# Expert phase: the low-half split of the down weights moves from the vector engine to GpSimd, and the split-done semaphore becomes one for up pieces and one for down pieces

A Trainium2 kernel in raw Bass, reviewed for correctness before it was run.

## The reference

~~~python
import numpy as np
import jax
import jax.numpy as jnp
def _softmax(x, axis=-1):
    return jax.nn.softmax(x, axis=axis)
def _gelu(x):
    return jax.nn.gelu(x, approximate=True)
def _silu(x):
    return jax.nn.silu(x)
def _sigmoid(x):
    return jax.nn.sigmoid(x)
def _layernorm(x, axis=-1, eps=1e-05):
    m = jnp.mean(x, axis=axis, keepdims=True)
    v = jnp.var(x, axis=axis, keepdims=True)
    return (x - m) / jnp.sqrt(v + eps)
def _scatter_add(tgt, idx, src, axis=0):
    return tgt.at[idx].add(src)
def _segment_sum(src, seg, n):
    return jax.ops.segment_sum(src, seg, n)
kernel_name = 'mk_seq_postln_d1_jaxref_r4_318cc2'
def setup_inputs(seed: int=0):
    np.random.seed(seed)
    _w = jnp.asarray
    def _L0_attn_setup():
        import jax, jax.numpy as jnp
        import numpy as np
        key = jax.random.key(seed)
        ks = jax.random.split(key, 5)
        B, S, D = (1, 1024, 512)
        H, Dh = (16, 128)
        scale = 1.0 / np.sqrt(D).astype(np.float32)
        return {'x': jax.random.normal(ks[0], (B, S, D), dtype=jnp.float32), 'W_K': jax.random.normal(ks[1], (H, Dh, D), dtype=jnp.float32) * scale, 'W_Q': jax.random.normal(ks[2], (H, Dh, D), dtype=jnp.float32) * scale, 'W_V': jax.random.normal(ks[3], (H, Dh, D), dtype=jnp.float32) * scale, 'W_O': jax.random.normal(ks[4], (D, H * Dh), dtype=jnp.float32) * scale}
    _L0_attn_in = _L0_attn_setup()
    def _L0_ffn_setup():
        import jax, jax.numpy as jnp
        import numpy as np
        B, T = (1, 128)
        DIM = 512
        MOE_INTER = 352
        N_EXPERTS = 64
        TOPK = 6
        N_SHARED = 2
        SHARED_INTER = N_SHARED * MOE_INTER
        CAPACITY = 128
        ROUTE_SCALE = 1.0
        key = jax.random.key(seed)
        ks = jax.random.split(key, 8)
        def w(k, shape, fan_in):
            return jax.random.normal(k, shape, jnp.float32) * fan_in ** (-0.5)
        return {'x': jax.random.normal(ks[0], (B, T, DIM), jnp.float32), 'gate_w': w(ks[1], (N_EXPERTS, DIM), DIM), 'w1': w(ks[2], (N_EXPERTS, MOE_INTER, DIM), DIM), 'w2': w(ks[3], (N_EXPERTS, DIM, MOE_INTER), MOE_INTER), 'w3': w(ks[4], (N_EXPERTS, MOE_INTER, DIM), DIM), 'sw1': w(ks[5], (SHARED_INTER, DIM), DIM), 'sw2': w(ks[6], (DIM, SHARED_INTER), SHARED_INTER), 'sw3': w(ks[7], (SHARED_INTER, DIM), DIM)}
    _L0_ffn_in = _L0_ffn_setup()
    _d = {'L0_attn_x': _L0_attn_in['x'], 'L0_attn_W_K': _L0_attn_in['W_K'], 'L0_attn_W_Q': _L0_attn_in['W_Q'], 'L0_attn_W_V': _L0_attn_in['W_V'], 'L0_attn_W_O': _L0_attn_in['W_O'], 'L0_ffn_gate_w': _L0_ffn_in['gate_w'], 'L0_ffn_w1': _L0_ffn_in['w1'], 'L0_ffn_w2': _L0_ffn_in['w2'], 'L0_ffn_w3': _L0_ffn_in['w3'], 'L0_ffn_sw1': _L0_ffn_in['sw1'], 'L0_ffn_sw2': _L0_ffn_in['sw2'], 'L0_ffn_sw3': _L0_ffn_in['sw3']}
    _x0 = _d['L0_attn_x']
    _d['L0_attn_x'] = jax.random.normal(jax.random.fold_in(jax.random.key(seed), 1), (1, 2048, 512), dtype=_x0.dtype)
    del _x0
    return _d
def reference(L0_attn_x, L0_attn_W_K, L0_attn_W_Q, L0_attn_W_V, L0_attn_W_O, L0_ffn_gate_w, L0_ffn_w1, L0_ffn_w2, L0_ffn_w3, L0_ffn_sw1, L0_ffn_sw2, L0_ffn_sw3):
    def _L0_attn_ref(x, W_K, W_Q, W_V, W_O):
        import jax, jax.numpy as jnp
        import numpy as np
        b, pos, d_model = x.shape
        d_head = W_K.shape[1]
        k = jnp.einsum('ihd,bpd->biph', W_K, x)
        q = jnp.einsum('ihd,bpd->biph', W_Q, x)
        v = jnp.einsum('ihd,bpd->biph', W_V, x)
        scores = jnp.einsum('biph,biqh->biqp', k, q)
        mask = jnp.tril(jnp.ones((pos, pos), dtype=x.dtype))
        masked = scores * mask - jnp.float32(10000000000.0) * (1.0 - mask)
        attn = jax.nn.softmax(masked / jnp.sqrt(jnp.float32(d_head)), axis=-1)
        z = jnp.einsum('biqp,biph->biqh', attn, v)
        z_flat = jnp.transpose(z, (0, 2, 1, 3)).reshape(b, pos, -1)
        out = jnp.einsum('df,bqf->bqd', W_O, z_flat)
        return out
    def _L0_ffn_ref(x, gate_w, w1, w2, w3, sw1, sw2, sw3):
        import jax, jax.numpy as jnp
        import numpy as np
        B, T = (1, 128)
        DIM = 512
        MOE_INTER = 352
        N_EXPERTS = 64
        TOPK = 6
        N_SHARED = 2
        SHARED_INTER = N_SHARED * MOE_INTER
        CAPACITY = 128
        ROUTE_SCALE = 1.0
        Bb, Tt, D = x.shape
        xf = x.reshape(-1, D)
        N = xf.shape[0]
        logits = xf @ gate_w.T
        scores = jax.nn.softmax(logits, axis=-1)
        gate_vals, idx = jax.lax.top_k(scores, TOPK)
        gate_vals = gate_vals * ROUTE_SCALE
        E = gate_w.shape[0]
        fe = idx.reshape(-1)
        ft = jnp.repeat(jnp.arange(N), TOPK)
        onehot = (fe[:, None] == jnp.arange(E)[None, :]).astype(jnp.int32)
        pos = jnp.take_along_axis(jnp.cumsum(onehot, axis=0) - 1, fe[:, None], axis=1)[:, 0]
        keep = pos < CAPACITY
        buf = jnp.full((E, CAPACITY), N, dtype=jnp.int32)
        buf = buf.at[fe, pos].set(ft.astype(jnp.int32), mode='drop')
        xpad = jnp.concatenate([xf, jnp.zeros((1, D), xf.dtype)], axis=0)
        xe = xpad[buf]
        h = jax.nn.silu(jnp.einsum('ecd,eid->eci', xe, w1)) * jnp.einsum('ecd,eid->eci', xe, w3)
        ye = jnp.einsum('eci,edi->ecd', h, w2)
        pc = jnp.minimum(pos, CAPACITY - 1)
        op = ye[fe, pc] * keep[:, None].astype(ye.dtype)
        routed = (op * gate_vals.reshape(-1)[:, None]).reshape(N, TOPK, D).sum(axis=1)
        z = jax.nn.silu(xf @ sw1.T) * (xf @ sw3.T) @ sw2.T
        return (routed + z).reshape(Bb, Tt, D)
    x = L0_attn_x
    x = _layernorm(x + _L0_attn_ref(x, L0_attn_W_K, L0_attn_W_Q, L0_attn_W_V, L0_attn_W_O), axis=-1)
    x = _layernorm(x + _L0_ffn_ref(x, L0_ffn_gate_w, L0_ffn_w1, L0_ffn_w2, L0_ffn_w3, L0_ffn_sw1, L0_ffn_sw2, L0_ffn_sw3), axis=-1)
    return x
_drawn_inputs = setup_inputs
def setup_inputs(seed=0):
    import zlib
    import numpy as np
    out = dict(_drawn_inputs(seed))
    spreads = {}
    factors = {}
    for name, (base, spread) in spreads.items():
        noise = np.random.default_rng([zlib.crc32(name.encode()), seed]).standard_normal(out[name].shape)
        drawn = base * np.exp(spread * noise) if base else spread * noise
        out[name] = jnp.asarray(drawn.astype(out[name].dtype))
    for name, factor in factors.items():
        out[name] = (out[name] * factor).astype(out[name].dtype)
    return out
~~~

## The kernel before

This version passed the check below.

Parts that the change does not touch are left out, as marked.

~~~python
from contextlib import ExitStack
import numpy as np
import concourse.bass as bass
from concourse import mybir
P = 128
F32 = mybir.dt.float32
F32R = mybir.dt.float32r
BF16 = mybir.dt.bfloat16
I32 = mybir.dt.int32
U32 = mybir.dt.uint32
ALU = mybir.AluOpType
ACT = mybir.ActivationFunctionType
AX_X = mybir.AxisListType.X
SEQ, DM, HEADS, DH = 2048, 512, 16, 128
EXPERTS, INTER, TOPK, CAPACITY = 64, 352, 6, 128
SHARED_PARTS = 2
EPS = 1e-5
MASKED = -1.0e10
LOG_LEAST = -87.3365
DT = DM // P
CHUNK = 512
CHUNKS = SEQ // CHUNK
RPC = CHUNK // P
TILES = SEQ // P
PAIRS = HEADS // 2
SCALE = float(1.0 / np.sqrt(np.float32(DH)))
INTER_TILES = [(0, 128), (128, 128), (256, 96)]
SLOTS = EXPERTS * CAPACITY
PASSES = ((0, 0), (0, 1), (1, 0))
def after(i, per, k):
    return i * per + (per + k)
NB = 4
# ... lines 33 to 36 left out
def wait_apart(eng, waited, sem, value):
    eng.wait_ge(sem, value)
    eng.sem_inc(waited, 1)
def attention_plan():
    units = [(h, c) for c in range(CHUNKS) for h in range(2)]
    plan = []
    AHEAD = 2
# ... lines 44 to 89 left out
def attention(nc, xT, x_parts, w_qkv, z_dram, gathered_x):
    plan, units = attention_plan()
    BANKS = 4
    TURNS = 3
# ... lines 94 to 122 left out
    with ExitStack() as ctx:
        def sb(name, shape, dt):
            return ctx.enter_context(nc.sbuf_tensor(name, shape, dt))
        def ps(name, shape, dt=F32):
            return ctx.enter_context(nc.psum_tensor(name, shape, dt))
        def sem(name):
            return ctx.enter_context(nc.semaphore(name))
# ... lines 130 to 210 left out
        @block.gpsimd
        def _(pool):
            nc.gpsimd.memset(zeros[:], 0.0).then_inc(pool_const, 1)
            nc.gpsimd.memset(ident[:], 0.0).then_inc(const_step, 1)
            nc.gpsimd.memset(causal_bf[:], 0.0).then_inc(const_step, 1)
            pool.wait_ge(const_step, 2)
            nc.gpsimd.affine_select(out=ident[:], in_=ident[:], compare_op=ALU.not_equal, fill=1.0,
                                    base=0, pattern=[[-1, P]], channel_multiplier=1).then_inc(pool_const, 1)
# ... lines 219 to 265 left out
        def _(act):
            def split_w(base, pieces=range(DT)):
                for dt in pieces:
                    act.wait_ge(w_in[dt % 2], base * (16 // 2) + (16 * (dt // 2) + 16))
# ... lines 270 to 357 left out
        def _(dve):
# ... lines 359 to 364 left out
            dve.sem_inc(z_done, n_units)
            def split_w(base, pieces=range(DT)):
                for dt in pieces:
                    dve.wait_ge(w_hi_made, base + (dt + 1))
                    nc.vector.tensor_tensor(w_sb[1][:, dt], w_raw[:, dt % 2], w_sb[0][:, dt].bitcast(F32),
                                            ALU.subtract).then_inc(w_split, 1)
            def split_x(c, dt):
                dve.wait_ge(x_hi, x_pieces.index((c, dt)) + 1)
                nc.vector.tensor_tensor(x_place(1, c, dt), x_raw_place(c, dt),
                                        x_place(0, c, dt).bitcast(F32), ALU.subtract).then_inc(x_lo, 1)
            split_w(0, range(2))
            for dt in range(DT):
# ... lines 377 to 379 left out
            def project(i, job):
                dve.wait_ge(proj_hi, after(i, n_proj, proj_at[job] + 1))
                nc.vector.tensor_tensor(proj_dst(1, job), bank[:, job_at[job] % BANKS],
                                        proj_dst(0, job).bitcast(F32), ALU.subtract).then_inc(proj_lo, 1)
            for job in early:
                project(-1, job)
                for c, dt in pieces_after_job[job]:
                    split_x(c, dt)
            with dve.Fori(0, PAIRS) as i:
# ... lines 389 to 428 left out
                for step in plan:
# ... lines 430 to 433 left out
                    if step[0] == "turn":
# ... lines 435 to 437 left out
                        nc.vector.tensor_tensor(pT_sb[1][:, n % TURNS, lo_col:], turned[:, n % TURNS, lo_col:],
                                                pT_sb[0][:, n % TURNS, lo_col:].bitcast(F32),
                                                ALU.subtract).then_inc(turn_lo, 1)
                    if step[0] == "inverse":
                        inverse(*step[1:])
# ... lines 443 to 454 left out
        def _(pe):
# ... lines 456 to 460 left out
            def take(i, n):
# ... lines 462 to 464 left out
                if old[0] == "s":
                    pe.wait_ge(exp_done, after(i, n_exp, exp_at[old] + 1 - back * n_exp))
                elif old[0] == "norm":
                    pe.wait_ge(spread_done, after(i, n_units, unit_at[old[1:]] + 1 - back * n_units))
                else:
                    pe.wait_ge(proj_lo, after(i, n_proj, proj_at[old] + 1 - back * n_proj))
                return bank[:, n % BANKS]
            def project(i, job):
# ... lines 473 to 562 left out
def project_and_route(nc, z_dram, w_o, gate_w, x_rows, x1_dram, x1T_parts, gathered_x, routes):
    slot_of, gate_of = routes
    BIG = 1 << 20
    with ExitStack() as ctx:
        def sb(name, shape, dt=F32):
            return ctx.enter_context(nc.sbuf_tensor(name, shape, dt))
        def ps(name, shape, dt=F32):
            return ctx.enter_context(nc.psum_tensor(name, shape, dt))
        def sem(name):
            return ctx.enter_context(nc.semaphore(name))
        LOOPS = TILES // NB - 2
        GROUP = 2
        LATE = (12, 14)
# ... lines 576 to 650 left out
        LN_STEPS = 9
        CHOOSE_STEPS, GATE_STEPS = 6, 4
        ROUTE_STEPS = CHOOSE_STEPS + GATE_STEPS + 5
        @block.gpsimd
        def _(pool):
            nc.gpsimd.memset(ident[:], 0.0).then_inc(pool_step, 1)
            nc.gpsimd.memset(before_bf[:], 1.0).then_inc(pool_step, 1)
            nc.gpsimd.iota(iota_i[:], pattern=[[1, EXPERTS]], base=0, channel_multiplier=0).then_inc(pool_const, 1)
            pool.wait_ge(pool_step, 2)
            nc.gpsimd.affine_select(out=ident[:], in_=ident[:], compare_op=ALU.not_equal, fill=1.0,
                                    base=0, pattern=[[-1, P]], channel_multiplier=1).then_inc(pool_const, 1)
# ... lines 662 to 665 left out
            with pool.Fori(0, TILES // NB) as i:
                for k in range(NB):
                    wait_apart(pool, waited, placed, done(i, k))
                    for n in range(TOPK):
                        nc.gpsimd.indirect_dma_start(
                            flat, bass.IndirectOffsetOnAxis(ap=slot[:, k % 2, n:n + 1], axis=0), x1[:, k], None,
                            bounds_check=last_slot, oob_is_err=False).then_inc(moved, 16)
                    pool.wait_ge(moved, done(i, k, 16 * TOPK))
                    pool.sem_inc(rows_left, 1)
        @block.sync
# ... lines 676 to 824 left out
        def _(dve):
# ... lines 826 to 836 left out
            def split_wo(g):
                dve.wait_ge(wo_hi, g + 1)
                part = slice(g * GROUP, (g + 1) * GROUP)
                nc.vector.tensor_tensor(wo[1][:, part], wo_raw[:, part], wo[0][:, part].bitcast(F32),
                                        ALU.subtract).then_inc(wo_split, 1)
            def split_z(i, k):
                dve.wait_ge(z_hi, done(i, k))
                nc.vector.tensor_tensor(z[1][:, k % 2], z_raw[:, k % 2], z[0][:, k % 2].bitcast(F32),
                                        ALU.subtract).then_inc(z_lo, 1)
            def normalise(i, k):
                link = chained(ln_chain, i, k, LN_STEPS, 0)
# ... lines 848 to 863 left out
            def split_x1T(i, k):
# ... lines 865 to 867 left out
                nc.vector.tensor_tensor(xT_part[1][:, k % 2].rearrange("p t n -> p (t n)"), t_ps[:],
                                        xT_part[0][:, k % 2].rearrange("p t n -> p (t n)").bitcast(F32),
                                        ALU.subtract).then_inc(t_split, 1)
            def choose(i, k):
                link = chained(route_chain, i, k, ROUTE_STEPS, 0)
# ... lines 873 to 885 left out
                nc.vector.tensor_copy(chosen_bf[:], chosen[:]).then_inc(chosen_ready, 1)
                assert made[route_chain] == CHOOSE_STEPS, made[route_chain]
            def gates(i, k):
                link = chained(route_chain, i, k, ROUTE_STEPS, CHOOSE_STEPS)
# ... lines 890 to 894 left out
                link(nc.vector.tensor_scalar(gate[:], top_e[:, 0:TOPK], small[:, 5:6], None, ALU.mult))
                assert made[route_chain] == CHOOSE_STEPS + GATE_STEPS, made[route_chain]
            def places(i, k):
                link = chained(route_chain, i, k, ROUTE_STEPS, CHOOSE_STEPS + GATE_STEPS)
# ... lines 899 to 915 left out
                link(nc.vector.tensor_tensor(slot[:, k % 2], place[:], full[:], ALU.add))
                dve.sem_inc(placed, 1)
                dve.wait_ge(c_read, done(i, k))
                assert made[route_chain] == ROUTE_STEPS, made[route_chain]
            def step(i, k):
                if exists(i, k - 1):
# ... lines 922 to 942 left out
            for k in range(NB):
                step(0, k)
            with dve.Fori(0, LOOPS) as i:
                for k in range(NB, 2 * NB):
                    step(i, k)
# ... lines 948 to 955 left out
def experts(nc, gathered_x, x1_dram, x1T_parts, w13, w2, s13, s2, y_dram, base_dram):
    with ExitStack() as ctx:
        def sb(name, shape, dt=F32):
            return ctx.enter_context(nc.sbuf_tensor(name, shape, dt))
        def ps(name, shape, dt=F32):
            return ctx.enter_context(nc.psum_tensor(name, shape, dt))
        def sem(name):
            return ctx.enter_context(nc.semaphore(name))
        BODIES = 8
        NE = EXPERTS // BODIES
        NS = TILES * SHARED_PARTS // BODIES
        UNITS = [("s", u // 3) if u % 3 == 2 else ("e", 2 * (u // 3) + u % 3) for u in range(NE + NS)]
        NU = len(UNITS)
        unit_of = {unit: u for u, unit in enumerate(UNITS)}
        PIECES = [(2 * INTER, P)] * DT + [(DM, rows) for _, rows in INTER_TILES]
        NP = len(PIECES)
        IT = len(INTER_TILES)
        UP, DOWN = range(DT), range(DT, NP)
        pieces_of_step = []
        for e in range(0, NE, 2):
            pieces_of_step += [[(e + 1, p) for p in UP[2:]] + [(e, p) for p in DOWN],
                               [(e + 1, p) for p in DOWN] + [(e + 2, p) for p in UP[:2]],
                               [(e + 2, p) for p in UP[2:]] + [(e + 3, p) for p in UP[:2]]]
        pieces = [piece for step in pieces_of_step for piece in step]
        NQ = len(pieces)
        EARLY = [q for q in range(NQ) if pieces[q][0] >= NE]
        assert EARLY == list(range(EARLY[0], NQ)) and len(pieces_of_step) == NU
        SLOTS_RAW = 8
        assert NQ % SLOTS_RAW == 0
        PER_SLOT = 16 * NQ // SLOTS_RAW
        shared_of_step = {0: range(0, DT), 1: range(DT, NP), 3: range(NP, NP + DT), 4: range(NP + DT, 2 * NP)}
        def piece_at(n, p):
            return pieces.index((n, p)) if (n, p) in pieces else pieces.index((n + NE, p)) - NQ
        raw = sb("w_raw4", [P, SLOTS_RAW, 2 * INTER])
        s_raw = sb("s_raw", [P, 2, 2 * INTER])
        up_w = [sb(f"up_{n}", [P, 2, DT, 2 * INTER], F32R) for n in ("hi", "lo")]
        down_w = [sb(f"down_{n}", [P, 2, IT, DM], F32R) for n in ("hi", "lo")]
        s_up = [sb(f"s_up_{n}", [P, SHARED_PARTS, DT, 2 * INTER], F32R) for n in ("hi", "lo")]
        s_down = [sb(f"s_down_{n}", [P, SHARED_PARTS, IT, DM], F32R) for n in ("hi", "lo")]
        rows_in = sb("rows_in", [P, 2, DM])
        eT = [sb(f"eT_{n}", [P, 2, DT * P], F32R) for n in ("hi", "lo")]
        sT = sb("sT", [P, 2, 2, DT * P], F32R)
        act_sb = sb("act_sb", [P, 2, INTER])
        h_sb = sb("h_sb", [P, 2, INTER])
        hT = [sb(f"hT_{n}", [P, 2, IT * P], F32R) for n in ("hi", "lo")]
# ... lines 1001 to 1008 left out
        for u in range(NU):
# ... lines 1010 to 1012 left out
            if u + 1 < NU and UNITS[u + 1][0] == "e":
                tjobs.append(("x", u + 1))
        assert len(tjobs) % 2 == 0 and NU % 2 == 0 and NE % 2 == 0
        NT = len(tjobs)
        t_at = {job: n for n, job in enumerate(tjobs)}
        pool_step = sem("pool_step4")
        pool_const = sem("pool_const4")
        s_in = [sem(f"s_in{n}") for n in range(2)]
        s_hi = sem("s_hi")
        s_lo = sem("s_lo")
        raw_in = [sem(f"raw_in{n}") for n in range(SLOTS_RAW)]
        w_hi = sem("w_hi")
        w_lo = sem("w_lo")
        rows_loaded = [sem(f"rows_loaded{n}") for n in range(2)]
        sT_loaded = [sem(f"sT_loaded{n}") for n in range(2)]
        t_ready = sem("t4_ready")
        t_hi = sem("t4_hi")
        t_lo = sem("t4_lo")
        up_ready = sem("up_ready")
        silu_ready = sem("silu_ready")
        h_ready = sem("h_ready")
        down_ready = sem("down_ready")
        y_read = sem("y_read")
        x1_loaded = [sem(f"x1_loaded{n}") for n in range(2)]
        ys_read = sem("ys_read")
# ... lines 1038 to 1040 left out
        def job_before(n):
            return n == 0
        def dst_of(part, n, p, up, down):
            rows = PIECES[p][1]
            return up[part][:, n, p, :] if p < DT else down[part][0:rows, n, p - DT, :]
        def weights(up_src, down_src, p):
# ... lines 1047 to 1050 left out
            return down_src[:, first:first + rows, :].rearrange("a p n -> (a p) n")
        def raw_of(buffer, slot, p):
            cols, rows = PIECES[p]
            return buffer[0:rows, slot, 0:cols]
        @block.gpsimd
        def _(pool):
            nc.gpsimd.memset(ident[:], 0.0).then_inc(pool_step, 1)
            pool.wait_ge(pool_step, 1)
            nc.gpsimd.affine_select(out=ident[:], in_=ident[:], compare_op=ALU.not_equal, fill=1.0,
                                    base=0, pattern=[[-1, P]], channel_multiplier=1).then_inc(pool_const, 1)
            for k in range(SHARED_PARTS * NP):
                half, p = k // NP, k % NP
                if k >= 2:
                    pool.wait_ge(s_lo, k - 1)
                pool.dma_start(raw_of(s_raw, k % 2, p), weights(s13[half:half + 1], s2[half:half + 1], p)
                               ).then_inc(s_in[k % 2], 16)
        @block.sync
        def _(sp):
            for slot in range(SLOTS_RAW):
                sp.sem_inc(raw_in[slot], PER_SLOT - 16 * len([q for q in EARLY if q % SLOTS_RAW == slot]))
            def load_piece(e, q):
                p = pieces[q][1]
                sp.dma_start(raw_of(raw, q % SLOTS_RAW, p), weights(w13[bass.ds(e, 1)], w2[bass.ds(e, 1)], p)
                             ).then_inc(raw_in[q % SLOTS_RAW], 16)
            def load_rows(i, n):
                back = t_at["x", unit_of["e", (n - 2) % NE]] - (NT if n < 2 else 0)
                sp.wait_ge(t_ready, after(i, NT, back + 1))
                e = (i * NE + n) % EXPERTS if n == NE else i * NE + n
                sp.dma_start(rows_in[:, n % 2], gathered_x[bass.ds(e, 1)].rearrange("a p n -> (a p) n")
                             ).then_inc(rows_loaded[n % 2], 16)
            sp.dma_start(rows_in[:, 0], gathered_x[0]).then_inc(rows_loaded[0], 16)
            for q in EARLY:
                load_piece(pieces[q][0] - NE, q)
            with sp.Fori(0, BODIES) as i:
                for u, (kind, n) in enumerate(UNITS):
                    if u + 1 == NU or UNITS[u + 1][0] == "e":
                        load_rows(i, NE if u + 1 == NU else UNITS[u + 1][1])
                    if kind == "s" and n % 2 == 0:
                        s = n // 2
                        back = unit_of["s", (2 * s - 3) % NS] - (NU if s < 2 else 0)
                        sp.wait_ge(up_ready, after(i, NU, back + 1))
                        for part in range(2):
                            sp.dma_start(sT[:, s % 2, part].bitcast(F32),
                                         x1T_parts[bass.ds(i * (NS // 2) + s, 1), part].rearrange("a p n -> (a p) n")
                                         ).then_inc(sT_loaded[s % 2], 16)
                        sp.wait_ge(ys_stored[s % 2], after(i, 16 * NS // 4, 16 * (s // 2)))
                        t = i * (NS // 2) + s
                        sp.dma_start(ys_sb[:, s % 2], x1_dram[bass.ds(t * P, P)]).then_inc(x1_loaded[s % 2], 16)
                    for piece in pieces_of_step[u]:
                        q = pieces.index(piece)
                        sp.wait_ge(w_lo, after(i, NQ, q - SLOTS_RAW + 1))
                        load_piece((i * NE + piece[0]) % EXPERTS if piece[0] >= NE else i * NE + piece[0], q)
            for slot in range(SLOTS_RAW):
                sp.wait_ge(raw_in[slot], PER_SLOT * (BODIES + 1))
            sp.wait_ge(rows_loaded[0], 16 * (EXPERTS // 2 + 1))
        @block.scalar
        def _(act):
            act.sem_inc(w_hi, NQ - len(EARLY))
            act.sem_inc(y_read, NE)
            for n in range(2):
                act.sem_inc(y_stored[n], 16 * NE // 2)
                act.sem_inc(ys_stored[n], 16 * NS // 4)
            def split_piece(i, q):
                n, p = pieces[q]
                back = unit_of["e", (n - 2) % NE] - (NU if n < 2 else 0)
                act.wait_ge(up_ready if p < DT else down_ready, after(i, NU, back + 1))
                act.wait_ge(raw_in[q % SLOTS_RAW], after(i, PER_SLOT, 16 * (q // SLOTS_RAW) + 16))
                nc.scalar.activation(dst_of(0, n % 2, p, up_w, down_w), raw_of(raw, q % SLOTS_RAW, p),
                                     ACT.Copy).then_inc(w_hi, 1)
            def split_shared(k):
                half, p = k // NP, k % NP
                act.wait_ge(s_in[k % 2], 16 * (k // 2) + 16)
                nc.scalar.activation(dst_of(0, half, p, s_up, s_down), raw_of(s_raw, k % 2, p),
                                     ACT.Copy).then_inc(s_hi, 1)
            def turned(i, job):
# ... lines 1126 to 1128 left out
                if job[0] == "x":
                    e = UNITS[u][1]
                    back = unit_of["e", (e - 2) % NE] - (NU if e < 2 else 0)
                    act.wait_ge(up_ready, after(i, NU, back + 1))
                    nc.scalar.activation(eT[0][:, e % 2], t_ps[:, n % 2], ACT.Copy).then_inc(t_hi, 1)
                else:
# ... lines 1135 to 1137 left out
                    nc.scalar.activation(hT[0][0:96, u % 2, 2 * P:3 * P], t_ps[0:96, n % 2, 2 * P:3 * P],
                                         ACT.Copy).then_inc(t_hi, 1)
            def result(i, u, wrapped):
                kind, n = UNITS[u]
                if kind == "s" and n % 2 == 0:
                    return
                if kind == "e":
                    act.wait_ge(down_ready, after(i, NU, u + 1 - (NU if wrapped else 0)))
                    per = 16 * NE // 2
                    act.wait_ge(y_stored[n % 2], after(i, per, 16 * (n // 2) - (per if wrapped else 0)))
                    nc.scalar.activation(y_sb[:, n % 2], y_ps[:], ACT.Copy).then_inc(y_read, 1)
                    act.wait_ge(y_read, after(i, NE, n + 1 - (NE if wrapped else 0)))
                    e = i * NE + (n - (NE if wrapped else 0))
                    act.dma_start(y_dram[bass.ds(e, 1)].rearrange("a p n -> (a p) n"), y_sb[:, n % 2]
                                  ).then_inc(y_stored[n % 2], 16)
                else:
                    s = n // 2
                    act.wait_ge(ys_read, after(i, NS // 2, s + 1 - (NS // 2 if wrapped else 0)))
                    t = i * (NS // 2) + (s - (NS // 2 if wrapped else 0))
                    act.dma_start(base_dram[bass.ds(t * P, P)], ys_sb[:, s % 2]).then_inc(ys_stored[s % 2], 16)
            def body(i, first):
                for u, (kind, n) in enumerate(UNITS):
                    if not (first and u == 0):
                        turned(i, ("h", (u - 1) % NU))
                    if u == 0 and kind == "e":
                        turned(i, ("x", 0))
                    if first and u == 0:
                        for q in EARLY[DT:]:
                            split_piece(-1, q)
                    if not (first and u < 2):
                        result(i, (u - 2) % NU, u < 2)
                    mine = [pieces.index(piece) for piece in pieces_of_step[u]]
                    for q in mine[:3]:
                        split_piece(i, q)
                    act.wait_ge(up_ready, after(i, NU, u + 1))
                    act.wait_ge(h_ready, after(i, NU, u - 1))
# ... lines 1174 to 1176 left out
                    for q in mine[3:]:
                        split_piece(i, q)
                    if first:
                        for k in shared_of_step.get(u, ()):
                            split_shared(k)
            for q in EARLY[:DT]:
                split_piece(-1, q)
            body(0, True)
            with act.Fori(1, BODIES) as i:
                body(i, False)
            turned(BODIES, ("h", NU - 1))
            result(BODIES, NU - 2, True)
            result(BODIES, NU - 1, True)
            for n in range(2):
                act.wait_ge(y_stored[n], (16 * NE // 2) * (BODIES + 1))
                act.wait_ge(ys_stored[n], (16 * NS // 4) * (BODIES + 1))
        @block.vector
        def _(dve):
            dve.sem_inc(w_lo, NQ - len(EARLY))
            dve.sem_inc(t_lo, NT)
            dve.sem_inc(h_ready, NU)
            dve.sem_inc(ys_read, NS // 2)
            def shared_result(i, u, wrapped):
                kind, n = UNITS[u]
                if kind == "e" or n % 2 == 0:
                    return
                s = n // 2
                per = 16 * NS // 4
                back = per if wrapped else 0
                dve.wait_ge(down_ready, after(i, NU, u + 1 - (NU if wrapped else 0)))
                dve.wait_ge(x1_loaded[s % 2], i * per + (16 * (s // 2) + 16 - back))
                nc.vector.tensor_tensor(ys_sb[:, s % 2], ys_ps[:], ys_sb[:, s % 2], ALU.add).then_inc(ys_read, 1)
            def split_piece(i, q):
                n, p = pieces[q]
                dve.wait_ge(w_hi, after(i, NQ, q + 1))
                nc.vector.tensor_tensor(dst_of(1, n % 2, p, up_w, down_w), raw_of(raw, q % SLOTS_RAW, p),
                                        dst_of(0, n % 2, p, up_w, down_w).bitcast(F32),
                                        ALU.subtract).then_inc(w_lo, 1)
            def split_shared(k):
                half, p = k // NP, k % NP
                dve.wait_ge(s_hi, k + 1)
                nc.vector.tensor_tensor(dst_of(1, half, p, s_up, s_down), raw_of(s_raw, k % 2, p),
                                        dst_of(0, half, p, s_up, s_down).bitcast(F32),
                                        ALU.subtract).then_inc(s_lo, 1)
            def turned(i, job):
                n = t_at[job]
                dve.wait_ge(t_hi, i * NT + n)
                u = job[1]
                if job[0] == "x":
                    e = UNITS[u][1]
                    nc.vector.tensor_tensor(eT[1][:, e % 2], t_ps[:, n % 2], eT[0][:, e % 2].bitcast(F32),
                                            ALU.subtract).then_inc(t_lo, 1)
                else:
                    nc.vector.tensor_tensor(hT[1][:, u % 2, 0:2 * P], t_ps[:, n % 2, 0:2 * P],
                                            hT[0][:, u % 2, 0:2 * P].bitcast(F32), ALU.subtract)
                    nc.vector.tensor_tensor(hT[1][0:96, u % 2, 2 * P:3 * P], t_ps[0:96, n % 2, 2 * P:3 * P],
                                            hT[0][0:96, u % 2, 2 * P:3 * P].bitcast(F32),
                                            ALU.subtract).then_inc(t_lo, 1)
            def body(i, first):
                for u, (kind, n) in enumerate(UNITS):
                    if not (first and u == 0):
                        turned(i, ("h", (u - 1) % NU))
                    if u == 0 and kind == "e":
                        turned(i, ("x", 0))
                    if first and u == 0:
                        for q in EARLY[DT:]:
                            split_piece(-1, q)
                    if not (first and u < 2):
                        shared_result(i, (u - 2) % NU, u < 2)
                    mine = [pieces.index(piece) for piece in pieces_of_step[u]]
                    for q in mine[:3]:
                        split_piece(i, q)
                    dve.wait_ge(silu_ready, i * NU + (u + 1))
                    job = t_at["h", (u - 2) % NU]
                    if u >= 2:
                        dve.wait_ge(t_ready, after(i, NT, job + 1))
                    elif u == 1:
                        dve.wait_ge(t_ready, after(i, NT, 1))
                    else:
                        dve.wait_ge(t_ready, after(i, NT, t_at["h", NU - 2] + 1 - NT))
                    nc.vector.tensor_tensor(h_sb[:, u % 2], act_sb[:, u % 2], h_ps[:, u % 2, 1, 0:INTER],
                                            ALU.mult).then_inc(h_ready, 1)
                    if u + 1 < NU and UNITS[u + 1][0] == "e":
                        turned(i, ("x", u + 1))
                    for q in mine[3:]:
                        split_piece(i, q)
                    if first:
                        for k in shared_of_step.get(u, ()):
                            split_shared(k)
            for q in EARLY[:DT]:
                split_piece(-1, q)
            body(0, True)
            with dve.Fori(1, BODIES) as i:
                body(i, False)
            turned(BODIES, ("h", NU - 1))
            shared_result(BODIES, NU - 1, True)
        @block.tensor
        def _(pe):
            pe.sem_inc(t_ready, NT + 1)
            pe.sem_inc(up_ready, NU)
            pe.sem_inc(down_ready, NU)
            pe.wait_ge(pool_const, 1)
            def turn(i, job):
# ... lines 1280 to 1282 left out
                if job[0] == "x":
                    e = UNITS[u][1]
                    pe.wait_ge(rows_loaded[e % 2], i * (16 * NE // 2) + (16 * (e // 2) + 16))
                    for d in range(DT):
                        mark = nc.tensor.transpose(t_ps[:, n % 2, d * P:(d + 1) * P],
                                                   rows_in[:, e % 2, d * P:(d + 1) * P], ident[:])
                else:
                    pe.wait_ge(h_ready, after(i, NU, u + 1 - (NU if job_before(n) else 0)))
                    for k, (first, rows) in enumerate(INTER_TILES):
                        mark = nc.tensor.transpose(t_ps[0:rows, n % 2, k * P:(k + 1) * P],
                                                   h_sb[:, u % 2, first:first + rows], ident[:])
                mark.then_inc(t_ready, 1)
            def up(i, u, first_body):
                kind, n = UNITS[u]
                pe.wait_ge(h_ready, after(i, NU, u - 1))
                if kind == "e":
                    pe.wait_ge(t_lo, after(i, NT, t_at["x", u]))
                    pe.wait_ge(w_lo, after(i, NQ, piece_at(n, DT - 1) + 1))
                    lhs = [eT[m][:, n % 2] for m in range(2)]
                    rhs = [up_w[m][:, n % 2] for m in range(2)]
                else:
                    s = n // 2
                    pe.wait_ge(sT_loaded[s % 2], i * (32 * NS // 4) + (32 * (s // 2) + 32))
                    if first_body:
                        pe.wait_ge(s_lo, NP * (n % 2) + DT)
                    lhs = [sT[:, s % 2, m] for m in range(2)]
                    rhs = [s_up[m][:, n % 2] for m in range(2)]
                for k in range(2):
                    for d in range(DT):
                        for a, b in PASSES:
                            mark = nc.tensor.matmul(h_ps[:, u % 2, k, 0:INTER], lhs[a][:, d * P:(d + 1) * P],
                                                    rhs[b][:, d, k * INTER:(k + 1) * INTER],
                                                    start=d == 0 and (a, b) == PASSES[0],
                                                    stop=d == DT - 1 and (a, b) == PASSES[-1])
                mark.then_inc(up_ready, 1)
            def down(i, u, wrapped, first_body=False):
                kind, n = UNITS[u]
                pe.wait_ge(t_lo, after(i, NT, t_at["h", u]))
                if kind == "e":
                    pe.wait_ge(y_read, after(i, NE, n - (NE if wrapped else 0)))
                    pe.wait_ge(w_lo, after(i, NQ, piece_at(n, NP - 1) + 1 - (NQ if wrapped else 0)))
                    dst, rhs, opens, closes = y_ps, [down_w[m][:, n % 2] for m in range(2)], True, True
                else:
                    s = n // 2
                    pe.wait_ge(ys_read, after(i, NS // 2, s - (NS // 2 if wrapped else 0)))
                    if first_body:
                        pe.wait_ge(s_lo, NP * (n % 2 + 1))
                    dst, rhs, opens, closes = ys_ps, [s_down[m][:, n % 2] for m in range(2)], n % 2 == 0, n % 2 == 1
                for k, (first, rows) in enumerate(INTER_TILES):
                    for a, b in PASSES:
                        mark = nc.tensor.matmul(dst[:], hT[a][0:rows, u % 2, k * P:(k + 1) * P],
                                                rhs[b][0:rows, k],
                                                start=opens and k == 0 and (a, b) == PASSES[0],
                                                stop=closes and k == IT - 1 and (a, b) == PASSES[-1])
                mark.then_inc(down_ready, 1)
            def body(i, first):
                for u, (kind, n) in enumerate(UNITS):
                    if not (first and u == 0):
                        turn(i, ("h", (u - 1) % NU))
# ... lines 1342 to 1348 left out
            body(0, True)
            with pe.Fori(1, BODIES) as i:
                body(i, False)
            turn(BODIES, ("h", NU - 1))
            down(BODIES, NU - 1, True)
def combine(nc, y_dram, base_dram, out_rows, routes):
    slot_of, gate_of = routes
    with ExitStack() as ctx:
        def sb(name, shape, dt=F32):
            return ctx.enter_context(nc.sbuf_tensor(name, shape, dt))
        def sem(name):
            return ctx.enter_context(nc.semaphore(name))
        LOOPS = TILES // NB - 2
        LN_STEPS = 9
# ... lines 1363 to 1390 left out
        block = ctx.enter_context(nc.Block())
        @block.gpsimd
        def _(pool):
            flat = y_dram.rearrange("e c d -> (e c) d")
            last_slot = nc.gpsimd.to_reg(SLOTS - 1)
            def gather(i, k):
                if exists(i, k - NB):
                    pool.wait_ge(sum_chain, done(i, k - NB, TOPK))
                wait_apart(pool, waited, slots_ready, done(i, k))
                for n in range(TOPK):
                    nc.gpsimd.indirect_dma_start(
                        rows[:, k % NB, n], None, flat,
                        bass.IndirectOffsetOnAxis(ap=slot[:, k % NB, n:n + 1], axis=0),
                        bounds_check=last_slot, oob_is_err=False).then_inc(gathered[k % NB], 16)
            for k in range(NB):
                pool.wait_ge(cleared, k + 1)
                gather(0, k)
            with pool.Fori(0, TILES // NB - 1) as i:
                for k in range(NB, 2 * NB):
                    gather(i, k)
# ... lines 1411 to 1519 left out
def post_ln_layer(nc, xT, x_rows, w_qkv, w_o, gate_w, w13, w2, s13, s2, out):
    def dram(name, shape):
        return nc.dram_tensor(name, shape, F32, kind="Internal").ap()
# ... lines 1523 to 1529 left out
    with (
        nc.sbuf_tensor("slot_of", [P, TILES, TOPK], U32) as slot_of,
        nc.sbuf_tensor("gate_of", [P, TILES, TOPK], F32) as gate_of,
# ... lines 1533 to 1561 left out
def kernel(**inputs):
# ... lines 1563 to 1568 left out
    for name in ("xT", "x_rows", "w_qkv", "w_o", "gate_w", "w13", "w2", "s13", "s2"):
        a = _np.ascontiguousarray(lay_out(name, inputs, _np))
        arrays[f"in_{name}"] = a
        args.append(nc.dram_tensor(f"in_{name}", a.shape, _mybir.dt.from_np(a.dtype), kind="ExternalInput").ap())
    out = nc.dram_tensor("out", (SEQ, DM), F32, kind="ExternalOutput").ap()
# ... lines 1574 to 1577 left out
~~~

## The change

The expert phase splits each fp32 weight piece into a rounded high part (scalar engine) and a low remainder (vector engine) for three-pass matmuls. The change relieves the vector engine by giving the subtraction for the 24 down pieces of each body to GpSimd, while the vector engine keeps the 32 up pieces. The single count `w_lo` becomes `up_w_lo` and `down_w_lo`, each with one incrementing engine. The raw-slot reload on the sync queue and the matmul waits choose the count by the kind of piece.

~~~diff
--- before.py
+++ after.py
@@ -977,16 +977,20 @@
                                [(e + 1, p) for p in DOWN] + [(e + 2, p) for p in UP[:2]],
                                [(e + 2, p) for p in UP[2:]] + [(e + 3, p) for p in UP[:2]]]
         pieces = [piece for step in pieces_of_step for piece in step]
         NQ = len(pieces)
+        up_at = {piece: n for n, piece in enumerate(x for x in pieces if x[1] < DT)}
+        down_at = {piece: n for n, piece in enumerate(x for x in pieces if x[1] >= DT)}
+        NQU, NQD = len(up_at), len(down_at)
         EARLY = [q for q in range(NQ) if pieces[q][0] >= NE]
         assert EARLY == list(range(EARLY[0], NQ)) and len(pieces_of_step) == NU
+        assert all(pieces[q][1] < DT for q in EARLY)
         SLOTS_RAW = 8
         assert NQ % SLOTS_RAW == 0
         PER_SLOT = 16 * NQ // SLOTS_RAW
         shared_of_step = {0: range(0, DT), 1: range(DT, NP), 3: range(NP, NP + DT), 4: range(NP + DT, 2 * NP)}
-        def piece_at(n, p):
-            return pieces.index((n, p)) if (n, p) in pieces else pieces.index((n + NE, p)) - NQ
+        def up_piece_at(n, p):
+            return up_at[n, p] if (n, p) in up_at else up_at[n + NE, p] - NQU
         raw = sb("w_raw4", [P, SLOTS_RAW, 2 * INTER])
         s_raw = sb("s_raw", [P, 2, 2 * INTER])
         up_w = [sb(f"up_{n}", [P, 2, DT, 2 * INTER], F32R) for n in ("hi", "lo")]
         down_w = [sb(f"down_{n}", [P, 2, IT, DM], F32R) for n in ("hi", "lo")]
@@ -1021,9 +1025,10 @@
         s_hi = sem("s_hi")
         s_lo = sem("s_lo")
         raw_in = [sem(f"raw_in{n}") for n in range(SLOTS_RAW)]
         w_hi = sem("w_hi")
-        w_lo = sem("w_lo")
+        up_w_lo = sem("up_w_lo")
+        down_w_lo = sem("down_w_lo")
         rows_loaded = [sem(f"rows_loaded{n}") for n in range(2)]
         sT_loaded = [sem(f"sT_loaded{n}") for n in range(2)]
         t_ready = sem("t4_ready")
         t_hi = sem("t4_hi")
@@ -1063,8 +1068,16 @@
                 if k >= 2:
                     pool.wait_ge(s_lo, k - 1)
                 pool.dma_start(raw_of(s_raw, k % 2, p), weights(s13[half:half + 1], s2[half:half + 1], p)
                                ).then_inc(s_in[k % 2], 16)
+            pool.sem_inc(down_w_lo, NQD)
+            with pool.Fori(0, BODIES) as i:
+                for (n, p) in down_at:
+                    q = pieces.index((n, p))
+                    pool.wait_ge(w_hi, after(i, NQ, q + 1))
+                    nc.gpsimd.tensor_tensor(dst_of(1, n % 2, p, up_w, down_w), raw_of(raw, q % SLOTS_RAW, p),
+                                            dst_of(0, n % 2, p, up_w, down_w).bitcast(F32),
+                                            ALU.subtract).then_inc(down_w_lo, 1)
         @block.sync
         def _(sp):
             for slot in range(SLOTS_RAW):
                 sp.sem_inc(raw_in[slot], PER_SLOT - 16 * len([q for q in EARLY if q % SLOTS_RAW == slot]))
@@ -1097,9 +1110,14 @@
                         t = i * (NS // 2) + s
                         sp.dma_start(ys_sb[:, s % 2], x1_dram[bass.ds(t * P, P)]).then_inc(x1_loaded[s % 2], 16)
                     for piece in pieces_of_step[u]:
                         q = pieces.index(piece)
-                        sp.wait_ge(w_lo, after(i, NQ, q - SLOTS_RAW + 1))
+                        old = pieces[(q - SLOTS_RAW) % NQ]
+                        back = 0 if q >= SLOTS_RAW else 1
+                        if old[1] < DT:
+                            sp.wait_ge(up_w_lo, after(i, NQU, up_at[old] + 1 - back * NQU))
+                        else:
+                            sp.wait_ge(down_w_lo, after(i, NQD, down_at[old] + 1 - back * NQD))
                         load_piece((i * NE + piece[0]) % EXPERTS if piece[0] >= NE else i * NE + piece[0], q)
             for slot in range(SLOTS_RAW):
                 sp.wait_ge(raw_in[slot], PER_SLOT * (BODIES + 1))
             sp.wait_ge(rows_loaded[0], 16 * (EXPERTS // 2 + 1))
@@ -1191,9 +1209,9 @@
                 act.wait_ge(y_stored[n], (16 * NE // 2) * (BODIES + 1))
                 act.wait_ge(ys_stored[n], (16 * NS // 4) * (BODIES + 1))
         @block.vector
         def _(dve):
-            dve.sem_inc(w_lo, NQ - len(EARLY))
+            dve.sem_inc(up_w_lo, NQU - len(EARLY))
             dve.sem_inc(t_lo, NT)
             dve.sem_inc(h_ready, NU)
             dve.sem_inc(ys_read, NS // 2)
             def shared_result(i, u, wrapped):
@@ -1210,9 +1228,9 @@
                 n, p = pieces[q]
                 dve.wait_ge(w_hi, after(i, NQ, q + 1))
                 nc.vector.tensor_tensor(dst_of(1, n % 2, p, up_w, down_w), raw_of(raw, q % SLOTS_RAW, p),
                                         dst_of(0, n % 2, p, up_w, down_w).bitcast(F32),
-                                        ALU.subtract).then_inc(w_lo, 1)
+                                        ALU.subtract).then_inc(up_w_lo, 1)
             def split_shared(k):
                 half, p = k // NP, k % NP
                 dve.wait_ge(s_hi, k + 1)
                 nc.vector.tensor_tensor(dst_of(1, half, p, s_up, s_down), raw_of(s_raw, k % 2, p),
@@ -1244,9 +1262,10 @@
                     if not (first and u < 2):
                         shared_result(i, (u - 2) % NU, u < 2)
                     mine = [pieces.index(piece) for piece in pieces_of_step[u]]
                     for q in mine[:3]:
-                        split_piece(i, q)
+                        if pieces[q][1] < DT:
+                            split_piece(i, q)
                     dve.wait_ge(silu_ready, i * NU + (u + 1))
                     job = t_at["h", (u - 2) % NU]
                     if u >= 2:
                         dve.wait_ge(t_ready, after(i, NT, job + 1))
@@ -1258,9 +1277,10 @@
                                             ALU.mult).then_inc(h_ready, 1)
                     if u + 1 < NU and UNITS[u + 1][0] == "e":
                         turned(i, ("x", u + 1))
                     for q in mine[3:]:
-                        split_piece(i, q)
+                        if pieces[q][1] < DT:
+                            split_piece(i, q)
                     if first:
                         for k in shared_of_step.get(u, ()):
                             split_shared(k)
             for q in EARLY[:DT]:
@@ -1296,9 +1316,9 @@
                 kind, n = UNITS[u]
                 pe.wait_ge(h_ready, after(i, NU, u - 1))
                 if kind == "e":
                     pe.wait_ge(t_lo, after(i, NT, t_at["x", u]))
-                    pe.wait_ge(w_lo, after(i, NQ, piece_at(n, DT - 1) + 1))
+                    pe.wait_ge(up_w_lo, after(i, NQU, up_piece_at(n, DT - 1) + 1))
                     lhs = [eT[m][:, n % 2] for m in range(2)]
                     rhs = [up_w[m][:, n % 2] for m in range(2)]
                 else:
                     s = n // 2
@@ -1319,9 +1339,9 @@
                 kind, n = UNITS[u]
                 pe.wait_ge(t_lo, after(i, NT, t_at["h", u]))
                 if kind == "e":
                     pe.wait_ge(y_read, after(i, NE, n - (NE if wrapped else 0)))
-                    pe.wait_ge(w_lo, after(i, NQ, piece_at(n, NP - 1) + 1 - (NQ if wrapped else 0)))
+                    pe.wait_ge(down_w_lo, after(i, NQD, down_at[n, NP - 1] + 1 - (NQD if wrapped else 0)))
                     dst, rhs, opens, closes = y_ps, [down_w[m][:, n % 2] for m in range(2)], True, True
                 else:
                     s = n // 2
                     pe.wait_ge(ys_read, after(i, NS // 2, s - (NS // 2 if wrapped else 0)))
~~~

## The check

The check is the build for the chip, then a run in the instruction-level simulator with its race detector on. The run must end, and the outputs must be finite and agree with the reference within bounds. The ways it can end:

A. it passes
B. a data race: two accesses to the same memory (SBUF, PSUM or DRAM) that nothing orders, a PSUM bank conflict among them
C. a semaphore race: a wait that different increments can meet, or an increment or clear that is not ordered with a wait and can change what the wait sees
D. deadlock or hang: instructions wait on each other for ever, whether the build finds the cycle, the simulator stops, or the run times out
E. NaN or inf turns up in an output or on the way
F. wrong values: finite, but they differ from the reference by more than the check allows
G. a read of memory that was never written or still holds another tile's data, or an access out of bounds
H. the build refuses the kernel: no space, an operand or instruction that the hardware rules do not allow, or a check of the builder such as low-precision accumulation
I. the chip stops the program with an error

## The review, before the run

**Constants.** `NE`=8, `NS`=4, `NU`=12, `DT`=4, `NP`=7, so `NQ`=56, `NQU`=32 and `NQD`=24. Group 3 of `pieces` occupies q=42..55. Step 10 is (7,4), (7,5), (7,6), (8,0), (8,1) at q=47..51, and step 11 is q=52..55. `EARLY` is q=50..55, all up pieces, so the new assert holds.

**Counts of `up_w_lo`.** It starts at 32−6=26 and the early splits bring it to 32. `up` for e0 uses `up_piece_at(0, 3)` = 29−32 = −3, so it waits for 30, which is 26 plus the four early pieces of expert 8. For e1 it waits for 34. Both are right.

**Counts of `down_w_lo`.** It is seeded with 24 and gains 24 per body. `down` for e0 waits for 27. Only GpSimd increments it, first by the seed and after that only on its subtractions, so different increments do not compete to meet a wait.

**Slot reuse.** `old = pieces[(q - SLOTS_RAW) % NQ]` names the previous occupant. For q=2 in body 0 it is (8,0), with a threshold of 27, which the first early split meets.

**Data ordering of the moved subtraction.** GpSimd waits on `w_hi` at q+1, so the raw piece and the high part have landed. The scalar engine waited on `down_ready` before writing the high part, so the old low half is no longer being read. All operands are in SBUF, which suits the Trainium skill's "GPSIMD Engine Reference" (no PSUM access, ordinary elementwise `tensor_tensor`). The arithmetic is the same fp32 subtraction.

**Position of the new work in the GpSimd stream.** This place deserves the least trust. `pool.sem_inc(down_w_lo, NQD)` and the new `Fori` come after the loop over `SHARED_PARTS * NP` = 14 shared loads. From k=2 that loop executes `pool.wait_ge(s_lo, k - 1)`. Before the change, only `s_in` depended on how far this loop had advanced. Now the sync queue and TensorE depend on it too.

Tracing body 0:

- Sync, u=0, q=0: `old` is pieces[48]=(7,5), a down piece. The wait is `down_w_lo` ≥ 24+22+1−24 = 23. The semaphore is 0 until GpSimd reaches its `sem_inc`, so the load of q=0 is not issued.
- GpSimd: it issues k=0 and k=1, then waits for `s_lo` ≥ 1. Only `split_shared` on the vector engine increments `s_lo`, at the end of step 0 of `body(0, True)`.
- Vector, step 0: before `split_shared(0)` it must run `split_piece(0, 0)`, because q=0 is (1,2), an up piece. That waits for `w_hi` ≥ 57.
- Scalar: `w_hi` is 50 plus 6 early pieces, which is 56. The 57th increment is `split_piece(0, 0)`, which waits for `raw_in[0]` ≥ 112+16 = 128.
- `raw_in[0]` holds 112, since the early pieces use slots 2..7. The missing 16 come from the sync load of q=0.

The cycle is sync → GpSimd → vector → scalar → sync. Each stream executes its waits in order, so none can pass. It depends on no timing.

Seeding `down_w_lo` before the shared loop would not be enough. The sync wait for q=10 reuses the slot of q=2=(0,4) and needs `down_w_lo` ≥ 25. GpSimd would still be in the shared loads: after step 1 `s_lo` is at most 7, and k=9 needs 8, which comes in vector step 3. Vector step 2 needs q=10. The shared loads need another queue, or must be interleaved with the down splits.

**Remaining risks.** The build could object to the float32r output of a GpSimd subtraction, but its operands match the vector form in shape and dtype. DVE and GpSimd sharing an SBUF port costs time only. No unordered access or uninitialised read was found before the stall.

Chances: A 2%, B 1%, C 1%, D 92%, E 0%, F 1%, G 0%, H 3%, I 0%.

Forecast: D

## The result

The version deadlocked.

~~~text
DeadlockException: Deadlock detected!
simulate(): machine quiescent with 14 timeline(s) still parked — deadlock:
  core 0 I-11643: parked on SemWait { wait: SyncWait { sync_type: semaphore, id: 199, ant_name: Some("down_w_lo"), wait_mode: sem_ge_reg, wait_value: None, wait_reg: Some("SP_tmp_7290") }, receive_overhead_ns: 0 }
  core 0 I-7123: parked on SemWait { wait: SyncWait { sync_type: semaphore, id: 188, ant_name: Some("s_lo"), wait_mode: sem_ge_imm, wait_value: Some(1), wait_reg: None }, receive_overhead_ns: 8 }
  core 0 I-7912: parked on SemWait { wait: SyncWait { sync_type: semaphore, id: 189, ant_name: Some("raw_in0"), wait_mode: sem_ge_imm, wait_value: Some(128), wait_reg: None }, receive_overhead_ns: 8 }
  core 0 I-7914: parked on DeviceAcquire { device: Engine { engine: Activation, component: WAIT_STAGE }, role: OTHER, parts: DeviceParts { mask: 65535, mode: 0 } }
  core 0 I-8793: parked on SemWait { wait: SyncWait { sync_type: semaphore, id: 197, ant_name: Some("w_hi"), wait_mode: sem_ge_imm, wait_value: Some(57), wait_reg: None }, receive_overhead_ns: 7 }
  core 0 I-8795: parked on DeviceAcquire { device: Engine { engine: DVE, component: WAIT_STAGE }, role: OTHER, parts: DeviceParts { mask: 65535, mode: 0 } }
  core 0 I-8797: parked on DeviceAcquire { device: Engine { engine: DVE, component: WAIT_STAGE }, role: OTHER, parts: DeviceParts { mask: 65535, mode: 0 } }
  core 0 I-9350: parked on DeviceAcquire { device: Engine { engine: PE, component: WAIT_STAGE }, role: OTHER, parts: DeviceParts { mask: 65535, mode: 0 } }
  core 0 I-9350: parked on SemWait { wait: SyncWait { sync_type: semaphore, id: 209, ant_name: Some("h_ready"), wait_mode: sem_ge_imm, wait_value: Some(13), wait_reg: None }, receive_overhead_ns: 29 }
  core 0 I-9351: parked on DeviceAcquire { device: Engine { engine: PE, component: WAIT_STAGE }, role: OTHER, parts: DeviceParts { mask: 65535, mode: 0 } }
  core 0 I-9352: parked on DeviceAcquire { device: Engine { engine: PE, component: WAIT_STAGE }, role: OTHER, parts: DeviceParts { mask: 65535, mode: 0 } }
  core 0 I-9355: parked on DeviceAcquire { device: Engine { engine: PE, component: WAIT_STAGE }, role: OTHER, parts: DeviceParts { mask: 65535, mode: 0 } }
  Core 0: PL waits for DVE, DVE waits for ACT, ACT waits for SP, SP waits for PL.
  The program has branches, so an instruction said to be still to come may never run.
[cut]
~~~

## The repair

A later version passed the same check. Against the failing version:

~~~diff
--- before.py
+++ after.py
@@ -1057,32 +1057,44 @@
         def raw_of(buffer, slot, p):
             cols, rows = PIECES[p]
             return buffer[0:rows, slot, 0:cols]
         @block.gpsimd
         def _(pool):
             nc.gpsimd.memset(ident[:], 0.0).then_inc(pool_step, 1)
             pool.wait_ge(pool_step, 1)
             nc.gpsimd.affine_select(out=ident[:], in_=ident[:], compare_op=ALU.not_equal, fill=1.0,
                                     base=0, pattern=[[-1, P]], channel_multiplier=1).then_inc(pool_const, 1)
-            for k in range(SHARED_PARTS * NP):
+            def load_shared(k):
                 half, p = k // NP, k % NP
                 if k >= 2:
                     pool.wait_ge(s_lo, k - 1)
                 pool.dma_start(raw_of(s_raw, k % 2, p), weights(s13[half:half + 1], s2[half:half + 1], p)
                                ).then_inc(s_in[k % 2], 16)
+            def body(i, first):
+                for u in range(NU):
+                    for n, p in pieces_of_step[u]:
+                        if p < DT:
+                            continue
+                        q = pieces.index((n, p))
+                        pool.wait_ge(w_hi, after(i, NQ, q + 1))
+                        nc.gpsimd.tensor_tensor(dst_of(1, n % 2, p, up_w, down_w), raw_of(raw, q % SLOTS_RAW, p),
+                                                dst_of(0, n % 2, p, up_w, down_w).bitcast(F32),
+                                                ALU.subtract).then_inc(down_w_lo, 1)
+                    if first:
+                        for k in shared_of_step.get(u, ()):
+                            if k + 2 < SHARED_PARTS * NP:
+                                load_shared(k + 2)
             pool.sem_inc(down_w_lo, NQD)
-            with pool.Fori(0, BODIES) as i:
-                for (n, p) in down_at:
-                    q = pieces.index((n, p))
-                    pool.wait_ge(w_hi, after(i, NQ, q + 1))
-                    nc.gpsimd.tensor_tensor(dst_of(1, n % 2, p, up_w, down_w), raw_of(raw, q % SLOTS_RAW, p),
-                                            dst_of(0, n % 2, p, up_w, down_w).bitcast(F32),
-                                            ALU.subtract).then_inc(down_w_lo, 1)
+            load_shared(0)
+            load_shared(1)
+            body(0, True)
+            with pool.Fori(1, BODIES) as i:
+                body(i, False)
         @block.sync
         def _(sp):
             for slot in range(SLOTS_RAW):
                 sp.sem_inc(raw_in[slot], PER_SLOT - 16 * len([q for q in EARLY if q % SLOTS_RAW == slot]))
             def load_piece(e, q):
                 p = pieces[q][1]
                 sp.dma_start(raw_of(raw, q % SLOTS_RAW, p), weights(w13[bass.ds(e, 1)], w2[bass.ds(e, 1)], p)
                              ).then_inc(raw_in[q % SLOTS_RAW], 16)
             def load_rows(i, n):
~~~

## Which parts matter

Each of these was run through the same check:

- only the part of the repair at lines 1066 to 1066 (from `for k in range(SHARED_PARTS * NP):`) of the failing version: deadlocked, as before

## Why

The GpSimd block first runs the old loop of 14 shared loads. From k=2 each trip executes `pool.wait_ge(s_lo, k - 1)`. Only after that loop come `pool.sem_inc(down_w_lo, NQD)` and the `Fori` that subtracts the down pieces. The change made two other streams wait on `down_w_lo`, so they now depend on GpSimd leaving a loop that depends on them.

Positions in code order in the first body:

- **GpSimd** waits at k=2 for `s_lo` ≥ 1. The seed of `down_w_lo` lies after this point.
- **Vector** waits in `split_piece(0, 0)` at the start of step 0 for `w_hi` ≥ 57. `split_shared(0)`, which gives the first `s_lo`, stands near the end of that step.
- **Scalar** has done the six early pieces, so `w_hi` is 50+6=56. It waits in its own `split_piece(0, 0)` for `raw_in[0]` ≥ 112+16=128. The increment of `w_hi` to 57 is on the activation behind that wait.
- **Sync** seeded `raw_in[0]` with 112, and no early piece uses slot 0. The missing 16 come from loading q=0. Before that load stands the new wait for `old` = `pieces[48]` = (7,5), which asks for `down_w_lo` ≥ 24+23−24=23. The semaphore is still 0.

The report lists these four: `down_w_lo` against a register, `s_lo` with 1, `raw_in0` with 128 and `w_hi` with 57. It then states "PL waits for DVE, DVE waits for ACT, ACT waits for SP, SP waits for PL." The TensorE wait for `h_ready` 13 is a consequence: the seed is 12 and the first product stands later in vector step 0. The `WAIT_STAGE` entries name engine queue stages and carry no semaphore of their own.

**The repair.** Two parts act together by reading:

- `pool.sem_inc(down_w_lo, NQD)` now precedes every `s_lo` wait. `load_shared(0)` and `load_shared(1)` have none. This breaks the reported cycle.
- `body(0, True)` places the down splits of step u before the calls `load_shared(k + 2)` for the shared pieces of that step.

The second part is needed by the count. With the seed alone moved, q=10 replaces q=2=(0,4) and needs `down_w_lo` ≥ 25. Scalar step 2 also calls `result` for unit 0, whose `down_ready` needs `down_w_lo` ≥ 27. Both need real down splits. GpSimd would still be inside the 14 loads, because `s_lo` cannot exceed 7 before vector step 3 and k=9 needs 8. That variant was not run.

The new order follows the consumers. `load_shared(k + 2)` needs `s_lo` ≥ k+1, which `split_shared(k)` gives in the same step. All 14 loads are still issued: two up front and k+2 = 2..13 in steps 0, 1, 3 and 4. This cures the cycle; no wait was weakened. The subtraction, its `w_hi` wait, its increment and the order of the down pieces are unchanged. `Fori(1, BODIES)` only accounts for the body pulled out.

The one part run alone, line 1066, still deadlocked. It turns the loop into a function that nothing then calls. By reading, `s_in` would never rise and scalar would stop at `split_shared(0)`, a different stall, but that run's report is not shown. The runs show that this line does not suffice; they do not separate the other lines of the repair.

## On a chip

Yes, by reading it would hang on a chip: the cycle consists of semaphore waits in four in-order streams and depends on no timing. This rests on the code and on the Trainium skill's "Debugging Trainium Hangs", which lists an unsatisfiable set of semaphore waits as a cause of kernel hangs; no chip run is shown.

## The review in hindsight

The review was right in letter and in cause. The deciding step was to read the GpSimd block as one in-order stream: "the new `Fori` come after the loop over `SHARED_PARTS * NP` = 14 shared loads", with the observation that sync and TensorE now depend on how far that stream has advanced. (The quoted sentence in full names `pool.sem_inc(down_w_lo, NQD)` as well.)

It then followed the first unmet wait of each of the four streams with numbers. `w_hi` ≥ 57, `raw_in[0]` ≥ 128 and `s_lo` ≥ 1 appear in the report as forecast, and so does the order of the four engines. The threshold 23 on `down_w_lo` is held in a register in the report, so the run does not print it.

Its remark that seeding earlier would not be enough, and that the shared loads "need another queue, or must be interleaved with the down splits", matches the shape of the repair that passed. The seed-only variant itself was not run. No flaw that bears on the outcome was found in the reasoning.

## What to carry to other kernels

When work moves to another engine, read what already stands in front of it in that engine's stream, seeds included. A wait there that was harmless can become part of a cycle if the engines that satisfy it now depend on the moved work. Check that no initial semaphore increment stands behind a wait that depends on it, and place the moved work step by step in the order of its consumers. Then trace the first trip with the real semaphore values, and repeat the trace after moving the seed, since a second stall can lie behind the first.
